# A change to a kernel

A Trainium2 kernel in Tile. Each change is traced through the code before it is run; then its result is given, and at the end why.

## The inputs

From the reference program:

~~~python
kernel_name = 'mk_gnn_preln_d2_gnn_r16_0e59d2'
~~~

The reference program's inputs, by name, type and shape:

~~~text
x: float32 [3125, 256]
src: int32 [103125]
dst: int32 [103125]
edge_type_8: int32 [103125]
L0_gnn_W0: float32 [8, 256, 256]
L0_gnn_b0: float32 [256]
L0_gnn_W1: float32 [8, 256, 256]
L0_gnn_b1: float32 [256]
L1_gnn_W_nb: float32 [256, 256]
L1_gnn_b_nb: float32 [256]
L1_gnn_W_self: float32 [256, 256]
L1_gnn_b_self: float32 [256]
~~~

## The kernel

This version passes the check below. Parts that the changes do not touch are left out, as marked.

~~~python
import math
from contextlib import ExitStack
import concourse.bass as bass
import concourse.tile as tile
from concourse import mybir
from concourse._compat import with_exitstack
F32 = mybir.dt.float32
FR = mybir.dt.float32r
BF = mybir.dt.bfloat16
I32 = mybir.dt.int32
I16 = mybir.dt.int16
U8 = mybir.dt.uint8
AF = mybir.ActivationFunctionType
OP = mybir.AluOpType
AX = mybir.AxisListType
PSUM = bass.MemoryType.PSUM
DRAM = bass.MemoryType.DRAM
N = 3125
D = 256
R = 8
E = 103125
NT = 25
NP = NT * 128
NJ = 806
EP = NJ * 128
EPS = 1e-5
GN = 6
GC = 2
CAP = GC * 128
AB = 3
OT = 21 * GN
NG = 174 * AB
GW = NT * GN
GM = 128
NDA = 3
NDB = 3
SN = 2
SC = 3
NS = NDB * 128 // SN
NK = NT * R
SW = NK * SN
SQ = 32
ABOVE = 40.0
BELOW = 75.0
SHIFT = 10.0
TINY = 1e-36
ROUND = 12582912.0
BIG = 3.0e38
BLOCKS = [4, 4, 4, 4, 4, 2, 3]
GB = 14
AHEAD = 6
LAG = 5
SPLIT_A = 0.35
SPLIT_B = 0.45
SPLIT_L = 0.0
LATE = 100
AF_AHEAD = 4
def _slack(q):
    return 5.0 * math.sqrt(1e5 * max(q * (1.0 - q), 0.0)) / 33.0 + 4.0
def _chunk_range(j):
    e0, e1 = 128 * j, 128 * j + 127
    lo = e0 / 33.0 - _slack(e0 / E)
    hi = e1 / 33.0 + _slack(min(e1 / E, 1.0))
    return max(int(math.floor(lo)), 0), min(int(math.ceil(hi)), N)
JSA, JSB = (next(j for j in range(NJ) if _chunk_range(j)[1] >= 128 * n) for n in (NDA, NDB))
def _windows():
    ws = []
    j = JSA
    while j < NJ:
        lo, hi = _chunk_range(j)
        t = lo // 128
        pure = hi <= 128 * t + 127
        base = 128 * t if pure else min(lo, NP - 128)
        k = j
        while k < NJ and not (k > j and k == JSB):
# ... lines 76 to 78 left out
            k += 1
        ws.append((base, _chunk_range(k - 1)[1], j, k))
        j = k
    return ws
WINDOWS = _windows()
def _start_range(node):
    c = 33.0 * node
    q = min(c / E, 1.0)
    s = 5.0 * math.sqrt(1e5 * q * (1.0 - q)) + 64.0
    return max(int((c - s) // 128), 0), min(int((c + s) // 128) + 1, NJ)
GROUPS = [(GN * g, EP - CAP) for g in range(NG)] + [(SN * g, EP - 128) for g in range(NS)]
def _batches():
    out = []
    for g0, n, per, stride, size in ((0, NG, 2, 3, 29), (NG, NS, 4, 2, 32)):
        for a in range(0, n // per, size):
            b = min(size, n // per - a)
            lo, hi = [], []
            for i in range(b):
                for u in range(per):
                    j0, j1 = _start_range(GROUPS[g0 + (a + i) * per + u][0])
                    lo.append(j0 - stride * i)
                    hi.append(j1 - stride * i)
            out.append((g0 + a * per, b, per, stride, min(lo), max(hi) - min(lo)))
    return out
BATCHES = _batches()
PADC = 16
BASE = [128.0 * (j0 + stride * i) for _, b, per, stride, j0, _ in BATCHES for i in range(b) for _ in range(per)]
@with_exitstack
def gnn_kernel(ctx: ExitStack, tc, x, src_c, dst_c, et_c, src_r, dst_r, et_r, base, W0, b0, W1, b1,
               WnT, bn, WsT, bs, out):
    nc = tc.nc
    cst = ctx.enter_context(tc.tile_pool(name="cst", bufs=1))
    dr = ctx.enter_context(tc.tile_pool(name="dr", bufs=1, space=DRAM))
    tab0 = dr.tile([N, R * D], F32, name="tab0")
    tab1 = dr.tile([N, R * D], F32, name="tab1")
    pairs = dr.tile([EP, 3], F32, name="pairs")
    adj = dr.tile([NT, 128, NT * OT], BF, name="adj")
    sel = dr.tile([128, NDB * 128 // SQ, NK * SQ], U8, name="sel")
    x1d = dr.tile([NP, D], F32, name="x1d")
    hd = dr.tile([NP, D], F32, name="hd")
    sd = dr.tile([NP, D], F32, name="sd")
    nbd = dr.tile([NP, D], F32, name="nbd")
    xwd = dr.tile([NP, 2 * D], F32, name="xwd")
    def bcast(ap, n):
        return bass.AP(tensor=ap.tensor, offset=ap.offset, ap=[[0, 128], [1, n]])
    iota = cst.tile([128, 128], F32, name="iota")
    shf = cst.tile([128, 384], F32, name="shf")
    ident = shf[:, 128:256]
    shift = cst.tile([128, 1], F32, name="shift")
    ones = cst.tile([128, 128], F32, name="ones")
    idx = cst.tile([128, NJ], I32, name="idx")
    dwf = cst.tile([128, NJ], F32, name="dwf")
    starts = cst.tile([1, len(GROUPS)], I32, name="starts")
    tests = cst.tile([128, 4], F32, name="tests")
    fi = cst.tile([1, 1], I32, name="fi")
    bt0 = cst.tile([128, 2, D], F32, name="bt0")
    bt1 = cst.tile([128, 2, D], F32, name="bt1")
    bsn = cst.tile([128, 2, D], F32, name="bsn")
    def split(pool, src, shape, tag):
        hi = pool.tile(shape, FR, name=tag + "h", tag=tag + "h")
        lo = pool.tile(shape, FR, name=tag + "l", tag=tag + "l")
        nc.scalar.copy(hi, src)
        nc.vector.tensor_tensor(lo, src, hi, op=OP.subtract)
        return hi, lo
    def split_slow(pool, src, shape, tag):
        hi = pool.tile(shape, FR, name=tag + "h", tag=tag + "h")
        lo = pool.tile(shape, FR, name=tag + "l", tag=tag + "l")
        nc.scalar.copy(hi, src)
        yield 0
        nc.vector.tensor_tensor(lo, src, hi, op=OP.subtract)
        return hi, lo
    def transposes(pt, h):
        for k in range(2):
            nc.tensor.transpose(pt[:, 128 * k:128 * k + 128], h[:, 128 * k:128 * k + 128], ident)
        return pt[:, 0:256].rearrange("p (k d) -> p k d", k=2)
    def products_in(ps, hT, W, c0, c1):
        th, tl = hT
        wh, wl = W
        for k in range(2):
            for i, (a, b) in enumerate(((th, wh), (th, wl), (tl, wh))):
                nc.tensor.matmul(ps, a[:, k, :], b[:, k, c0:c1], start=k == 0 and i == 0, stop=k == 1 and i == 2)
            yield 0.65
    def run(gen):
        for _ in gen:
            pass
    def stats(pool, xt, mv):
        st = pool.tile([128, 6], F32, name="st", tag="st")
        nc.vector.bn_stats(st, xt)
        nc.vector.bn_aggr(mv, st)
    def scales(pool, mv, n):
        va = pool.tile([128, n, 1], F32, name="va", tag=f"va{n}")
        nc.vector.tensor_scalar(va, mv[:, :, 1:2], EPS, None, op0=OP.add)
        rs = pool.tile([128, n, 1], F32, name="rs", tag=f"rs{n}")
# ... lines 172 to 174 left out
        er = pool.tile([128, n, 1], F32, name="er", tag=f"er{n}")
        nc.vector.tensor_tensor(er, rs, va, op=OP.mult)
        nc.vector.tensor_tensor(er, er, rs, op=OP.mult)
        nc.vector.tensor_scalar(er, er, -0.5, 1.5, op0=OP.mult, op1=OP.add)
        nc.vector.tensor_tensor(rs, rs, er, op=OP.mult)
        nm = pool.tile([128, n, 1], F32, name="nm", tag=f"nm{n}")
        nc.vector.scalar_tensor_tensor(nm, mv[:, :, 0:1], -1.0, rs, op0=OP.mult, op1=OP.mult)
        yield 0
        return rs, nm
    def layernorm_relu(pool, xt, h):
        mv = pool.tile([128, 1, 2], F32, name="mv", tag="mv")
        stats(pool, xt, mv[:, 0, :])
        yield 0
        rs, nm = yield from scales(pool, mv, 1)
        nc.scalar.activation(h, xt, AF.Relu, bias=nm[:, 0, :], scale=rs[:, 0, :])
        yield 0
    def weights(pool, raws, W, eng, parts):
        hi = pool.tile([128, 2, R * D], FR, name="Wh", tag="Wh")
        lo = pool.tile([128, 2, R * D], FR, name="Wl", tag="Wl")
        for r in range(R):
            c = slice(D * r, D * r + D)
            raw = []
            def load(raw=raw, r=r):
                raw.append(raws.tile([128, 2, D], F32, name="raww", tag="traw", bufs=3))
                eng.dma_start(raw[0], W[r].rearrange("(k i) o -> i k o", k=2))
            def part(raw=raw, c=c):
                nc.scalar.copy(hi[:, :, c], raw[0])
                nc.vector.tensor_tensor(lo[:, :, c], raw[0], hi[:, :, c], op=OP.subtract)
            parts.append((load, part))
        return hi, lo
    def weights_sn(pool, raws):
        hi = pool.tile([128, 2, 2 * D], FR, name="Sh", tag="Sh")
        lo = pool.tile([128, 2, 2 * D], FR, name="Sl", tag="Sl")
        for k in range(2):
            raw = raws.tile([128, 2, D], F32, name="rawsn", tag="traw", bufs=3)
            nc.sync.dma_start(raw[:, 0, :], WsT[128 * k:128 * k + 128, :])
            nc.sync.dma_start(raw[:, 1, :], WnT[128 * k:128 * k + 128, :])
            rw = raw.rearrange("p a o -> p (a o)")
            nc.scalar.copy(hi[:, k, :], rw)
            nc.vector.tensor_tensor(lo[:, k, :], rw, hi[:, k, :], op=OP.subtract)
        return hi, lo
    slots = []
    def acquire():
        while not slots:
            yield 0
        return slots.pop(0)
    def fresh(pool):
        def get():
            yield from ()
            return pool.tile([128, 512], F32, name="psT", tag="psT")
        return get
    gate = {"n": 0}
    def relation_rows(wk, get, put, hT, W, bt, tab, t, depth=3, eng=nc.scalar):
        p = min(128, N - 128 * t)
        done = None
        for q in range(R // 2):
# ... lines 231 to 235 left out
            pre = wk.tile([128, 512], F32, name="pre", tag="pre")
# ... lines 237 to 239 left out
            row = wk.tile([128, 512], F32, name="row", tag="row", bufs=depth)
# ... lines 241 to 248 left out
    per = main.enter_context(tc.tile_pool(name="per", bufs=1))
    bld = ExitStack()
    pb = bld.enter_context(tc.tile_pool(name="pb", bufs=1, side="right"))
    iotw = pb.tile([128, SW, SC], I16, name="iotw")
    iota2 = pb.tile([128, GW, AB * GC], I16, name="iota2")
    gbase = pb.tile([128, NG, 2], I16, name="gbase")
    sbase = pb.tile([128, NS, 2], F32, name="sbase")
    acnt = per.tile([128, NG // AB], F32, name="acnt")
    scnt = per.tile([128, NS], F32, name="scnt")
    nodeg = per.tile([128, NT], F32, name="nodeg")
    gbuf = [per.tile([128, D + 2], F32, name=f"g{i}") for i in range(GB)]
    def constants():
        for g in gbuf:
            nc.gpsimd.memset(g[:, D:D + 2], 1.0)
        nc.gpsimd.memset(shift, SHIFT)
        nc.gpsimd.iota(iotw, pattern=[[1, SW], [0, SC]], base=0, channel_multiplier=0)
        nc.gpsimd.iota(iota2, pattern=[[1, GW], [0, AB * GC]], base=0, channel_multiplier=0)
        nc.gpsimd.memset(gbase, 0.0)
        for g in range(0, NG, GM):
            nc.gpsimd.iota(gbase[:, g:min(g + GM, NG), 0], pattern=[[GW, min(GM, NG - g)]], base=0,
                           channel_multiplier=0)
        nc.gpsimd.memset(sbase, 0.0)
        nc.gpsimd.iota(sbase[:, :, 1], pattern=[[SW, NS]], base=0, channel_multiplier=0,
                       allow_small_or_imprecise_dtypes=True)
    with ExitStack() as es:
        w0 = es.enter_context(tc.tile_pool(name="w0", bufs=1))
        xk = es.enter_context(tc.tile_pool(name="xk", bufs=4))
        wk = es.enter_context(tc.tile_pool(name="wk0", bufs=3))
        sm = es.enter_context(tc.tile_pool(name="sm0", bufs=4))
        pp = es.enter_context(tc.tile_pool(name="prep", bufs=1))
        p_tp = es.enter_context(tc.tile_pool(name="p_tp0", bufs=2, space=PSUM))
        p_T = es.enter_context(tc.tile_pool(name="p_T0", bufs=5, space=PSUM))
        p_f = es.enter_context(tc.tile_pool(name="p_f", bufs=1, space=PSUM))
        dif = pp.tile([128, 384], F32, name="dif")
        nc.gpsimd.iota(dif, pattern=[[1, 384]], base=-128, channel_multiplier=-1,
                       allow_small_or_imprecise_dtypes=True)
        nc.vector.tensor_scalar(shf, dif, 0.0, None, op0=OP.is_equal)
        nc.gpsimd.memset(ones, 1.0)
        nc.gpsimd.iota(iota, pattern=[[1, 128]], base=0, channel_multiplier=0,
                       allow_small_or_imprecise_dtypes=True)
        XG = 4
        xts = {}
        mvs = {}
        coef = {}
        group = {t: (g, min(g + XG, NT)) if t else (0, 1) for g in range(1, NT, XG) for t in range(g, g + XG)}
        group[0] = (0, 1)
        def load_x(t0):
            t1 = group[t0][1]
            xg = xk.tile([128, XG, D], F32, name="xg", tag="xg")
            nc.sync.dma_start(xg[:, :t1 - t0, :], x[128 * t0:128 * t1, :].rearrange("(t p) d -> p t d", p=128))
            for t in range(t0, t1):
                xts[t] = xg[:, t - t0, :]
# ... lines 301 to 310 left out
        def measure(t):
            if t < NT:
                t0, t1 = group[t]
                if t == t0:
                    mvs[t0] = sm.tile([128, t1 - t0, 2], F32, name="mv", tag=f"mv{t1 - t0}")
                    if t > 0 and t1 < NT:
                        load_x(t1)
                stats(sm, xts[t], mvs[t0][:, t - t0, :])
                yield
                if t == t1 - 1:
                    coef[t0] = yield from scales(sm, mvs.pop(t0), t1 - t0)
        def normalize(t):
            if t < NT:
                t0 = group[t][0]
                rs, nm = coef[t0]
                hs[t] = wk.tile([128, D], F32, name="h", tag="h")
                nc.scalar.activation(hs[t], xts.pop(t), AF.Relu, bias=nm[:, t - t0, :], scale=rs[:, t - t0, :])
        def transpose_h(t):
            return transposes(p_tp.tile([128, 512], F32, name="pt", tag="tp"), hs.pop(t))
        ints = {}
        for nm in ("d", "s", "e", "dr", "sr", "er"):
            ints[nm] = pp.tile([128, NJ], I32, name="i" + nm)
        stb = pp.tile([1, len(GROUPS)], F32, name="stb")
        dcp = pp.tile([128, PADC + NJ + PADC], I16, name="dcp")
        dcf = pp.tile([128, NJ], F32, name="dcf")
        scr = pp.tile([128, NJ], F32, name="scr")
        nodes = pp.tile([128, len(GROUPS)], I16, name="nodes")
        cnt = pp.tile([128, len(GROUPS)], F32, name="cnt")
        pr = pp.tile([128, NJ, 3], F32, name="pr")
        t1 = pp.tile([128, NJ], F32, name="t1")
        t2 = pp.tile([128, NJ], F32, name="t2")
        t3 = pp.tile([128, NJ], F32, name="t3")
        t4 = pp.tile([128, NJ], F32, name="t4")
        fs = {nm: pp.tile([128, NJ], F32, name="f" + nm) for nm in ("dr", "sr", "er")}
        def load_edges():
            for nm, srcd in (("d", dst_c), ("s", src_c), ("e", et_c), ("dr", dst_r), ("sr", src_r), ("er", et_r)):
                nc.sync.dma_start(ints[nm], srcd)
            nc.sync.dma_start(stb, base)
            for bt, lb in ((bt1, (b1, b1)), (bsn, (bs, bn))):
                for k in range(2):
                    nc.sync.dma_start(bt[:, k, :], bcast(lb[k], D))
        def quotient(q, v, n):
            nc.gpsimd.tensor_scalar(q, v, 1.0 / n, (n - 1) / (2.0 * n), op0=OP.mult, op1=OP.subtract)
            nc.gpsimd.tensor_scalar(q, q, ROUND, ROUND, op0=OP.add, op1=OP.subtract)
        def affine(o, v, m, w):
            nc.gpsimd.tensor_scalar(t4, v, float(m), None, op0=OP.mult)
            nc.gpsimd.tensor_tensor(o, t4, w, op=OP.add)
        def keys():
            for nm in ("dr", "sr", "er"):
                nc.gpsimd.tensor_copy(fs[nm], ints[nm])
            quotient(t1, fs["sr"], 128)
            quotient(t2, fs["dr"], GN)
            quotient(t3, t2, GM)
            affine(pr[:, :, 1], t1, -128, fs["sr"])
            affine(t2, t2, GW - GN, fs["dr"])
            affine(t2, t3, -GW * GM, t2)
            affine(pr[:, :, 0], t1, GN, t2)
            quotient(t2, fs["dr"], SN)
            affine(t2, t2, SW - SN, fs["dr"])
            affine(t3, t1, R, fs["er"])
            affine(pr[:, :, 2], t3, SN, t2)
            nc.gpsimd.dma_start(pairs.rearrange("(p j) k -> p (j k)", p=128), pr.rearrange("p j k -> p (j k)"))
        def prepare():
            nc.vector.tensor_copy(dcp[:, PADC:PADC + NJ], ints["d"])
            yield
            nc.vector.tensor_copy(dcf, ints["d"])
            yield
            nc.vector.scalar_tensor_tensor(idx, ints["s"], 8.0, ints["e"], op0=OP.mult, op1=OP.add)
            yield
            for i, (lo, hi, j0, j1) in enumerate(WINDOWS):
                nc.vector.tensor_scalar(dwf[:, j0:j1], dcf[:, j0:j1], float(lo), None, op0=OP.subtract)
                if i % 6 == 5:
                    yield
            yield
            mm = pp.tile([128, 4], F32, name="mm")
            nc.vector.tensor_reduce(mm[:, 0:1], dwf[:, JSA:], AX.X, OP.max)
            yield
            nc.vector.tensor_reduce(mm[:, 1:2], dwf[:, JSA:], AX.X, OP.min)
            nc.vector.tensor_scalar(mm[:, 1:2], mm[:, 1:2], -1.0, 127.0, op0=OP.mult, op1=OP.add)
            yield
            for k, (j, n) in enumerate(((JSA, NDA), (JSB, NDB))):
                nc.vector.tensor_reduce(mm[:, 2 + k:3 + k], dcf[:, :j], AX.X, OP.max)
                nc.vector.tensor_scalar(mm[:, 2 + k:3 + k], mm[:, 2 + k:3 + k], 128.0 * (n - 1), None, op0=OP.subtract)
            nc.vector.tensor_reduce(tests[:, 0:1], mm, AX.X, OP.max)
            yield
            nc.vector.tensor_scalar(scr, dcf, 128.0 * NDB, None, op0=OP.is_lt, op1=OP.add, accum_out=tests[:, 1:2])
            yield
            for g, b, per, stride, j0, w in BATCHES:
                cmp = pp.tile([128, 1792], BF, name="cmp", tag="cmp", bufs=2)
                cv = cmp[:, :b * per * w].rearrange("p (b u w) -> p b u w", b=b, u=per)
                win = dcp[:, PADC + j0:PADC + j0 + 1]
                win = bass.AP(tensor=win.tensor, offset=win.offset, ap=[win.ap[0], [stride, b], [0, per], [1, w]])
                nv = nodes[:, g:g + b * per].rearrange("p (b u) -> p b u", b=b)
                nc.vector.tensor_tensor(cv, win, nv[:, :, :, None].to_broadcast([128, b, per, w]), op=OP.is_lt)
                yield
                nc.vector.tensor_reduce(cnt[:, g:g + b * per], cv.rearrange("p b u w -> p (b u) w"), AX.X, OP.add)
                yield
            for g0, g1 in ((0, 300), (300, NG), (NG, NG + NS)):
                pc = p_f.tile([1, 512], F32, name="pc", tag="pf")
                nc.tensor.matmul(pc[:, :g1 - g0], ones[:, 0:1], cnt[:, g0:g1], start=True, stop=True)
                yield
                nc.vector.tensor_tensor(stb[:, g0:g1], stb[:, g0:g1], pc[:, :g1 - g0], op=OP.add)
                nc.vector.tensor_scalar(starts[:, g0:g1], stb[:, g0:g1], float(GROUPS[g0][1]), 0.0,
                                        op0=OP.min, op1=OP.max)
                yield
        prep = prepare()
# ... lines 417 to 425 left out
        for t in range(NT):
# ... lines 427 to 429 left out
            for q in range(R // 2):
# ... lines 431 to 447 left out
                if t == 0 and q == 3:
                    load_edges()
                    constants()
                    nc.gpsimd.memset(dcp[:, :PADC], -1.0)
                    nc.gpsimd.memset(dcp[:, PADC + NJ:], 32767.0)
                    for g0, g1, step in ((0, NG, GN), (NG, NG + NS, SN)):
                        nc.gpsimd.iota(nodes[:, g0:g1], pattern=[[step, g1 - g0]], base=0, channel_multiplier=0)
                    keys()
                if t >= 2 and q % 2 == 1:
                    next(prep, None)
            run(norm)
            run(rows)
        run(prep)
    lay = main.enter_context(ExitStack())
    op_ = lay.enter_context(tc.tile_pool(name="oh", bufs=AHEAD + 4))
    wv = lay.enter_context(tc.tile_pool(name="wv", bufs=2))
    wk = lay.enter_context(tc.tile_pool(name="wk", bufs=2))
    sm = lay.enter_context(tc.tile_pool(name="sm", bufs=4))
    gs = lay.enter_context(tc.tile_pool(name="gs", bufs=3))
    ps_ = main.enter_context(tc.tile_pool(name="ps", bufs=1, space=PSUM))
    bank = [ps_.tile([128, 512], F32, name=f"bank{i}") for i in range(6)]
    dbank = [ps_.tile([128, 512], F32, name=f"dbank{i}") for i in range(2)]
    SUMS = bank[2:4]
    urgent = []
    later = []
    clock = {"credit": 0.0}
    def advance(queue):
        for g in list(queue):
            try:
                clock["credit"] -= next(g)
            except StopIteration:
                queue.remove(g)
    def drain(queue):
        while queue:
            tick()
    def tick():
        clock["credit"] = min(clock["credit"] + 1.0, 1.2)
        advance(urgent)
        while later and clock["credit"] > 0:
            head = later[:1]
            advance(head)
            if not head:
                later.pop(0)
    def aggregate(tab, wid, nd, js, frac, wsum, begin, done, after):
        tv = tab.rearrange("n (r o) -> (n r) o", o=D)
        wins = [w for w in WINDOWS if w[2] >= js]
        spans = [[t for t in range(nd, NT) if lo <= min(128 * t + 127, N) and hi >= 128 * t] for lo, hi, _, _ in wins]
        writes = {t: sum(t in s for s in spans) for t in range(nd, NT)}
        left = dict(writes)
# ... lines 497 to 504 left out
        def gather(j):
            if j < NJ:
                nc.gpsimd.indirect_dma_start(
                    out=gbuf[j % GB][:, 0:D], out_offset=None, in_=tv,
                    in_offset=bass.IndirectOffsetOnAxis(ap=idx[:, j:j + 1], axis=0))
        def one_hot(j):
            if j < NJ:
                hot[j] = op_.tile([128, 128], FR, name="oh", tag="oh")
                nc.vector.tensor_scalar(hot[j], iota, dwf[:, j:j + 1], None, op0=OP.is_equal)
        def upper(j):
            if j < NJ and cut[j]:
                gh = gs.tile([128, D + 2], FR, name="gh", tag="gh")
                nc.scalar.copy(gh[:, :wid], gbuf[j % GB][:, :wid])
                halves[j] = [gh]
        def lower(j):
            if j < NJ and cut[j]:
                gl = gs.tile([128, D], FR, name="gl", tag="gl")
                nc.vector.tensor_tensor(gl, gbuf[j % GB][:, 0:D], halves[j][0][:, 0:D], op=OP.subtract)
                halves[j].append(gl)
        copied = set()
        busy = {}
        open_ = set()
        def enter(t):
            while busy.get(t % 2, t) != t:
                yield 0
            if t % 2 not in busy:
                busy[t % 2] = t
                begin(t)
        def leave(t):
            left[t] -= 1
            if not left[t]:
                urgent.append(done(t, SUMS[t % 2], lambda t=t: busy.pop(t % 2)))
        fresh_ = set(range(nd, NT))
        def first_of(t):
            new = t in fresh_
            fresh_.discard(t)
            return new
        def window(w, pw):
# ... lines 543 to 546 left out
            wt = wv.tile([128, D + 2], F32, name="wt", tag="wt")
# ... lines 548 to 566 left out
        turn = []
        for w, (lo, hi, j0, j1) in enumerate(wins):
            pure = spans[w] == [lo // 128] and lo % 128 == 0
            if pure:
# ... lines 571 to 574 left out
            else:
                pw = wsum[len(turn) % 2]
                while len(turn) >= 2 and turn[-2] not in copied:
                    tick()
                turn.append(w)
            for j in range(j0, j1):
                gather(j + LAG)
                upper(j + 3)
                lower(j + 2)
                one_hot(j + AHEAD)
                oh = hot.pop(j)
                new = j == j0 if not pure else first_of(t)
                end = j == j1 - 1 and not (pure and left[t] > 1)
                if j in halves:
                    gh, gl = halves.pop(j)
# ... lines 590 to 599 left out
            else:
                urgent.append(window(w, pw))
        drain(urgent)
    def ramp(points):
        def due(j):
            for (a, x), (b, y) in zip(points, points[1:]):
                if j < b:
                    return x + (y - x) * max(j + 1 - a, 0) / (b - a)
            return points[-1][1]
        return due
    def paced(gen, due, n, state):
        while state[0] < n * due and state[0] <= n:
            state[0] += 1
            c = next(gen, None)
            if c is None:
                state[0] = n + 1
            else:
                clock["credit"] -= c
    def dense(dn, tab, nd, done):
# ... lines 619 to 624 left out
        def load(i):
            if i < len(units):
                u, q = units[i]
                p = min(128, N - 128 * u)
                if q == 0:
                    sraw[u] = dn.tile([128, nq, R, SQ], U8, name="sraw", tag="sraw")
                    nc.sync.dma_start(sraw[u].rearrange("p a k d -> p a (k d)"),
                                      sel[:, :nq, R * SQ * u:R * SQ * (u + 1)])
                raw[i] = dn.tile([128, 2, D], F32, name="traw", tag="traw", bufs=3)
                nc.sync.dma_start(raw[i][:p].rearrange("p k o -> p (k o)"),
                                  tab[128 * u:128 * u + p, 512 * q:512 * q + 512])
        def stage(i, step):
            if i >= len(units):
                return
            u, q = units[i]
            p = min(128, N - 128 * u)
            if step == 0:
                th = dn.tile([128, 2, D], FR, name="dth", tag="dth")
                nc.scalar.copy(th[:p], raw[i][:p])
                fr[i] = [th]
            elif step == 1:
                sf = dn.tile([128, 2, n], FR, name="dsf", tag="dsf")
# ... lines 647 to 649 left out
            elif step == 2:
                tl = dn.tile([128, 2, D], FR, name="dtl", tag="dtl")
                nc.vector.tensor_tensor(tl[:p], raw.pop(i)[:p], fr[i][0][:p], op=OP.subtract)
                fr[i].append(tl)
            else:
                load(i + 3)
# ... lines 656 to 674 left out
    DPIECES = 6 + 4 * (NT * R // 2) + 1
    with ExitStack() as es:
        rw = es.enter_context(tc.tile_pool(name="rw", bufs=2))
        w1 = es.enter_context(tc.tile_pool(name="w1", bufs=1))
        dn = es.enter_context(tc.tile_pool(name="dn", bufs=2))
        ag = es.enter_context(tc.tile_pool(name="ag", bufs=2))
        ab = es.enter_context(tc.tile_pool(name="ab", bufs=2))
# ... lines 682 to 687 left out
        def fetch(kind, n):
            size, c, g0, top = (SC, 1, NG, NS) if kind == "s" else (AB, GC, 0, NG)
            while ahead[kind] < min(n, top):
                g = ahead[kind]
                m = min(size, top - g)
                ahead[kind] += m
                pg = ag.tile([128, size, c, 3], F32, name="pg" + kind, tag="pg" + kind, bufs=5)
                fetched[kind, g // size] = pg
                _, sts = nc.values_load_multi_w_load_instructions(
                    starts[0:1, g0 + g:g0 + g + m], engines=[mybir.EngineType.SP], min_val=0,
                    max_val=GROUPS[g0 + g][1], skip_runtime_bounds_check_because="clamped on chip to this range")
                for i, st in enumerate(sts):
                    nc.sync.dma_start(pg[:, i].rearrange("p c k -> p (c k)"),
                                      pairs[bass.ds(st, 128 * c), :].rearrange("(p c) k -> p (c k)", c=c))
        def selection():
            hot = {}
            prep_ = {}
            def one_hots(b, step):
                if SC * b >= NS:
                    return
                n = min(SC, NS - SC * b)
                g = SC * b
                if step == 0:
                    fetch("s", g + 4 * SC)
                    pg = fetched.pop(("s", b))
                    vf = ag.tile([128, SC, 2], F32, name="vf", tag="vf")
                    nc.vector.tensor_tensor(vf[:, :n], pg[:, :n, 0, 1:3], sbase[:, g:g + n], op=OP.subtract)
                    vi = ag.tile([128, 2, SC], I16, name="vi", tag="vi")
                    nc.vector.tensor_scalar(vi[:, :, :n], vf[:, :n].rearrange("p g k -> p k g"), -1.0, float(SW),
                                            op0=OP.max, op1=OP.min)
                    ol = ag.tile([128, 128, SC], BF, name="ols", tag="ols")
                    nc.vector.tensor_tensor(ol[:, :, :n], iotw[:, 0:128, :n],
                                            vi[:, None, 0, :n].to_broadcast([128, 128, n]), op=OP.is_equal)
                    prep_[b] = (ol, vi)
                else:
                    ol, vi = prep_.pop(b)
                    ov = ag.tile([128, SW, SC], BF, name="ovs", tag="ovs")
# ... lines 725 to 737 left out
            for g in range(NS + 3):
# ... lines 739 to 742 left out
                if 0 < g <= NS:
                    q, r = divmod(g - 1, SQ // SN)
                    if r == 0:
                        sq = ab.tile([128, NK, SQ], U8, name="sq", tag="sq")
# ... lines 747 to 760 left out
        SPIECES = NS + 7
        def adjacency():
# ... lines 763 to 769 left out
            def one_hots(b, step):
                if b >= last:
                    return
                if step == 0:
                    fetch("a", AB * (b + 4))
                    pg = fetched.pop(("a", b))
                    vi = ag.tile([128, 2, AB, GC], I16, name="via", tag="via")
                    nc.vector.tensor_tensor(vi.rearrange("p k a c -> p a c k"), pg[:, :, :, 0:2],
                                            gbase[:, AB * b:AB * b + AB, None, :].to_broadcast([128, AB, GC, 2]),
                                            op=OP.subtract)
                    vi = vi.rearrange("p k a c -> p k (a c)")
                    ol = ag.tile([128, 128, AB * GC], BF, name="ola", tag="ola")
# ... lines 782 to 784 left out
                else:
                    ol, vi = prep_.pop(b)
                    ov = ag.tile([128, GW, AB * GC], BF, name="ova", tag="ova")
# ... lines 788 to 796 left out
            for b in range(last + 1):
# ... lines 798 to 801 left out
                if b > 0:
                    t, r = divmod(b - 1, per_t)
                    if r == 0:
                        at = ab.tile([128, NT, OT], BF, name="at", tag="at")
                        if t == NT - 1:
                            for u in range(NT):
                                nc.gpsimd.memset(at[:, u, GN * AB * (last - b + 1):], 0.0)
                    w = GN * AB
                    nc.scalar.activation(at[:, :, w * r:w * r + w].rearrange("p u (i d) -> p i u d", i=AB),
                                         ps.rearrange("p (i u d) -> p i u d", i=AB, d=GN),
                                         AF.Copy, accum_out=acnt[:, b - 1:b])
                    if r == per_t - 1 or b == last:
                        if t < nrow:
                            yield 0
                            pn = bank[5]
                            for u in range(0, NT, 4):
                                m = min(4, NT - u)
                                nc.tensor.matmul(pn[0:2, :m * OT], onesr, at[:, u:u + m, :].rearrange("p u d -> p (u d)"),
                                                 start=u == 0, stop=u + m == NT)
                            yield 1.5
                            nc.vector.tensor_reduce(drow[:, OT * t:OT * t + OT],
                                                    pn[0:1, :4 * OT].rearrange("p (u d) -> p d u", u=4), AX.X, OP.add)
                        store = [(t, h, at) for h in range(5)]
                one_hots(b + 1, 0)
# ... lines 826 to 843 left out
        APIECES = 2 * NG // AB + 2 * nrow + 16
        drow = per.tile([1, nrow * OT], F32, name="drow")
        onesr = per.tile([128, 2], BF, name="onesr")
        nc.vector.tensor_copy(onesr, ones[:, 0:2])
        def after_a(t, pc, free):
# ... lines 849 to 851 left out
            h1 = wk.tile([128, D], F32, name="h", tag="h")
# ... lines 853 to 860 left out
            hT = yield from split_slow(wk, pt, [128, 2, 128], "hT")
            slots.append(slot)
            yield 0
            yield from relation_rows(rw, acquire, slots.append, hT, W1s, bt1, tab1, t)
            gate["n"] -= 1
        def dense_rows(pd):
            hi = rw.tile([128, 2, NDA * 128], FR, name="dh", tag="dh", bufs=1)
            lo = rw.tile([128, 2, NDA * 128], FR, name="dl", tag="dl", bufs=1)
            for c in range(2):
                nc.scalar.copy(hi[:, c, :], pd[c])
            def gen():
                yield 0
                for c in range(2):
                    nc.vector.tensor_tensor(lo[:, c, :], pd[c], hi[:, c, :], op=OP.subtract)
                slots.append(dbank[0])
                yield 0
                for t in range(NDA):
                    c = slice(128 * t, 128 * t + 128)
                    yield from relation_rows(rw, acquire, slots.append, (hi[:, :, c], lo[:, :, c]), W1s, bt1, tab1, t)
            urgent.append(gen())
        slots.append(bank[4])
        gens = {"s": selection(), "a": adjacency(), "d": dense(dn, tab0, NDA, dense_rows)}
        cnts = {"s": [0], "a": [0], "d": [0]}
        jd = JSA + 150
        pace_s = ramp([(JSA, 0.0), (jd - 4, 1.0)])
        pace_d = ramp([(jd, 0.0), (NJ - 60, 1.0)])
        pace_a = ramp([(jd - 10, 0.0), (NJ - 20, 1.0)])
        def frac_a(j):
            return 0.0 if j < jd else SPLIT_A if j < NJ - LATE else SPLIT_L
        def after_chunk_a(j):
            if parts and j >= JSA + 4 and (j - JSA) % 3 == 0:
                parts.pop(0)[1]()
                if len(parts) >= 3:
                    parts[2][0]()
            if j < jd:
                paced(gens["s"], pace_s(j), SPIECES, cnts["s"])
            else:
                paced(gens["d"], pace_d(j), DPIECES, cnts["d"])
            paced(gens["a"], pace_a(j), APIECES, cnts["a"])
        aggregate(tab0, D + 2, NDA, JSA, frac_a, bank[0:2], lambda t: None, after_a,
                  after_chunk_a)
        for k in "sad":
            run(gens[k])
    bld.close()
    big = main.enter_context(tc.tile_pool(name="big", bufs=1))
    tbl = main.enter_context(tc.tile_pool(name="tbl", bufs=2))
    ek = main.enter_context(tc.tile_pool(name="ek", bufs=2))
    aq = main.enter_context(tc.tile_pool(name="aq", bufs=4))
    slots[:] = [bank[4]]
    wsum = [bank[0][:, 0:D], bank[0][:, D:]]
    JOBS = [bank[1], bank[5]]
    dns = ExitStack()
    dn = dns.enter_context(tc.tile_pool(name="dnb", bufs=2))
    Wsn = weights_sn(big, dn)
    acc = big.tile([128, NT, 512], F32, name="acc")
    M0 = big.tile([128, D], F32, name="M0")
    bsm = big.tile([128, D], F32, name="bsm")
    smax = big.tile([128, D], F32, name="smax")
    smin = big.tile([128, D], F32, name="smin")
    first = [sum(BLOCKS[:i]) for i in range(len(BLOCKS))]
    block_of = [i for i, n in enumerate(BLOCKS) for _ in range(n)]
    final = len(BLOCKS) - 1
    tabs = {}
# ... lines 924 to 927 left out
    def runs(us):
        out_ = []
        for i, u in enumerate(us):
            if out_ and out_[-1][0] + out_[-1][2] == u:
                out_[-1][2] += 1
            else:
                out_.append([u, i, 1])
        return out_
    def partial(b, av, po, fresh):
        th, tl = tabs[b]
        n = BLOCKS[b]
        for u in range(n):
            nc.tensor.matmul(po[:OT], av[:, u, :], th[:, u, :], start=fresh and u == 0, stop=False)
            nc.tensor.matmul(po[:OT], av[:, u, :], tl[:, u, :], start=False, stop=u == n - 1)
            yield 0.43
    def jobs(b):
        loaded = {}
        def load(t):
            if t < NT:
                a = aq.tile([128, max(BLOCKS), OT], BF, name="a", tag="a")
                loaded[t] = a
                for u, i, n in runs(members[b]):
                    nc.sync.dma_start(a[:, i:i + n, :].rearrange("p a b -> p (a b)"),
                                      adj[t, :, OT * u:OT * (u + n)])
        def convert(t):
            if t < NT:
                a = aq.tile([128, max(BLOCKS), OT], FR, name="ar", tag="ar", bufs=3)
                nc.scalar.copy(a[:, :BLOCKS[b], :], loaded[t][:, :BLOCKS[b], :])
                loaded[t] = a
# ... lines 957 to 975 left out
    def begin_b(t):
        xin[t] = wk.tile([128, D], F32, name="xt", tag="xt", bufs=4)
        nc.sync.dma_start(xin[t], x[128 * t:128 * t + 128, :])
    def after_b(t, get, free=None):
# ... lines 980 to 982 left out
        rows = slice(128 * t, 128 * t + 128)
        p = min(128, N - 128 * t)
        x1 = wk.tile([128, D], F32, name="x1", tag="x1")
        if callable(get):
# ... lines 987 to 989 left out
            nc.vector.tensor_tensor(x1, pc, xin.pop(t), op=OP.add)
            slots.append(slot)
        else:
            nc.vector.tensor_tensor(x1, get[:, 0:D], xin.pop(t), op=OP.add)
            free()
        h = wk.tile([128, D], F32, name="h", tag="h")
# ... lines 996 to 1001 left out
        xw = wk.tile([128, 2, D], F32, name="xw", tag="xw")
        nc.vector.scalar_tensor_tensor(xw[:, 0, :], h, nodeg[:, t:t + 1], x1, op0=OP.mult, op1=OP.add)
        yield 0.22
        hT = yield from split_slow(wk, pt, [128, 2, 128], "hT")
        slots.append(slot)
        yield 0
        slot = yield from acquire()
# ... lines 1009 to 1014 left out
        if i == 0:
            while prog["jobs"] < b - 1:
                yield 0
            tabs[b] = [tbl.tile([128, max(BLOCKS), 512], FR, name=n, tag=n) for n in ("th", "tl")]
        while b not in tabs:
            yield 0
        members[b].append(t)
        th, tl = tabs[b]
        sn = wk.tile([128, 2, D], F32, name="sn", tag="sn")
        s, nb = sn[:, 0, :], sn[:, 1, :]
        ex = ek.tile([128, 512], F32, name="ex", tag="ex")
        if pos == 0:
            nc.vector.tensor_tensor(s, ps[:, 0:D], bsn[:, 0, :], op=OP.add)
            pm = transposes(bank[5], s)
            mcol = ek.tile([128, 2], F32, name="mcol", tag="mcol")
            nc.vector.tensor_reduce(mcol, pm, AX.X, OP.max)
            for k in range(2):
                nc.vector.tensor_scalar(ex[:, 128 * k:128 * k + 128], ident, mcol[:, k:k + 1], None, op0=OP.mult)
            pM = bank[1][:, 0:D]
            nc.tensor.matmul(pM, ones, ex[:, 0:D], start=True, stop=True)
            nc.scalar.copy(M0, pM)
            nc.vector.tensor_tensor(bsm, bsn[:, 0, :], M0, op=OP.subtract)
        nc.vector.tensor_tensor(ex[:, 0:D], ps[:, 0:D], bsm, op=OP.add)
        nc.vector.tensor_scalar(ex[:, 0:D], ex[:, 0:D], ABOVE, None, op0=OP.min)
        nc.vector.tensor_tensor(sn, ps.rearrange("p (k o) -> p k o", k=2), bsn, op=OP.add)
        slots.append(slot)
        yield 0
        nc.scalar.activation(ex[:, 0:D], ex[:, 0:D], AF.Exp, bias=shift)
        yield 0
        nc.vector.tensor_tensor(ex[:, D:], ex[:, 0:D], h, op=OP.mult)
        nc.scalar.copy(th[:, i, 0:D], ex[:, 0:D])
        yield 0
        nc.scalar.copy(th[:, i, D:], ex[:, D:])
        nc.vector.tensor_tensor(tl[:, i, 0:D], ex[:, 0:D], th[:, i, 0:D], op=OP.subtract)
        yield 0
        nc.vector.tensor_tensor(tl[:, i, D:], ex[:, D:], th[:, i, D:], op=OP.subtract)
        ready[b] += 1
        if ready[b] == BLOCKS[b] and b < final:
            later.append(jobs(b))
        yield 0
        wf = wk.tile([128, 2, D], F32, name="wf", tag="wf", bufs=1)
        nc.vector.tensor_tensor(wf[:, 0, :], nb, M0, op=OP.add)
        nc.vector.tensor_tensor(wf[:, 1, :], nb, M0, op=OP.add)
        nc.vector.tensor_tensor(wf[:, 0, :], wf[:, 0, :], wf[:, 1, :], op=OP.subtract)
        yield 0
        nc.scalar.activation(xw[:, 1, :], wf[:, 0, :], AF.Exp)
# ... lines 1061 to 1063 left out
        else:
            nc.vector.tensor_tensor(smax[:p], smax[:p], s[:p], op=OP.max)
            nc.vector.tensor_tensor(smin[:p], smin[:p], s[:p], op=OP.min)
        yield 0
        nc.sync.dma_start(xwd[rows, :], xw.rearrange("p k o -> p (k o)"))
        gate["n"] -= 1
    def dense_b(pd):
        dsb = dn.tile([128, 2, 128 * NDB], F32, name="dsb", tag="dsf")
        for c in range(2):
            nc.scalar.copy(dsb[:, c, :], pd[c])
        slots.append(dbank[0])
        JOBS.append(dbank[1])
        def get(t, slot):
            for c in range(2):
                nc.tensor.transpose(slot[:, 128 * c:128 * c + 128], dsb[:, c, 128 * t:128 * t + 128], ident)
            return slot[:, 0:D]
        def gen():
            for t in range(NDB):
                begin_b(t)
                yield 0
                yield 0
                yield from after_b(t, lambda slot: get(t, slot))
        urgent.append(gen())
    gd = dense(dn, tab1, NDB, dense_b)
    cd = [0]
# ... lines 1089 to 1093 left out
    def load_final(t):
        if t < NT:
            a = tq.tile([128, nf, OT], BF, name="af", tag="af", bufs=AF_AHEAD)
            for u, i, m in frun:
                nc.sync.dma_start(a[:, i:i + m].rearrange("p a b -> p (a b)"), adj[t, :, OT * u:OT * (u + m)])
            xw = tq.tile([128, 2, D], F32, name="xws", tag="xws", bufs=AF_AHEAD + 2)
            nc.sync.dma_start(xw[:OT].rearrange("p k o -> p (k o)"), xwd[OT * t:OT * t + OT, :])
            loads[t] = (a, xw)
    def convert_final(t):
        if t < NT:
            a = tq.tile([128, nf, OT], FR, name="afr", tag="afr", bufs=3)
            nc.scalar.copy(a, loads[t][0])
            loads[t] = (a, loads[t][1])
    def after_chunk_b(j):
        nonlocal tq
        paced(gd, pace_b(j), DPIECES, cd)
        if j == NJ - 20:
            dns.close()
            tq = main.enter_context(tc.tile_pool(name="tq", bufs=4))
            for t in range(AF_AHEAD):
                load_final(t)
    aggregate(tab1, D, NDB, JSB, lambda j: SPLIT_B, wsum, begin_b, after_b, after_chunk_b)
    def verdict():
        v = ek.tile([128, 2, D], F32, name="v2", tag="ex")
        nc.vector.scalar_tensor_tensor(v[:, 0, :], smax, ABOVE, M0, op0=OP.subtract, op1=OP.subtract)
        yield 0
        nc.vector.scalar_tensor_tensor(v[:, 1, :], M0, BELOW, smin, op0=OP.subtract, op1=OP.subtract)
        yield 0
        nc.vector.tensor_reduce(tests[:, 2:3], v, AX.XY, OP.max)
        yield 0
        tot = ek.tile([128, 2], F32, name="tot", tag="tot")
# ... lines 1125 to 1136 left out
        f = ek.tile([1, 4], F32, name="f", tag="f")
# ... lines 1138 to 1150 left out
    def finish_tile(t, num, den, xz):
        p = min(OT, N - OT * t)
        nc.gpsimd.tensor_tensor(num[:OT], num[:OT], den[:OT], op=OP.mult)
        nc.gpsimd.tensor_tensor(num[:OT], num[:OT], xz[:OT], op=OP.add)
        nc.sync.dma_start(out[OT * t:OT * t + p, :], num[:p])
# ... lines 1156 to 1159 left out
    for t in range(NT):
# ... lines 1161 to 1167 left out
        num = tq.tile([128, D], F32, name="num", tag="num", bufs=4)
        nc.scalar.copy(num[:OT], po[:OT, D:])
        den = tq.tile([128, D], F32, name="den", tag="den", bufs=4)
# ... lines 1171 to 1183 left out
    with tc.If(fv < 1):
        with ExitStack() as es:
            gl = es.enter_context(tc.tile_pool(name="gl", bufs=2))
            ga = es.enter_context(tc.tile_pool(name="ga", bufs=1))
            sm = es.enter_context(tc.tile_pool(name="smg", bufs=4))
            p_g = es.enter_context(tc.tile_pool(name="p_g", bufs=2, space=PSUM))
            p_T = es.enter_context(tc.tile_pool(name="p_Tg", bufs=2, space=PSUM))
            tbank = lambda: p_T.tile([128, 512], F32, name="psT", tag="psT")
# ... lines 1192 to 1197 left out
            dci = ga.tile([128, NJ], I32, name="dci")
            nc.sync.dma_start(dci, dst_c)
            dcf = ga.tile([128, NJ], F32, name="dcfg")
            nc.vector.tensor_copy(dcf, dci)
            def aggregate_any(tab):
                tv = tab.rearrange("n (r o) -> (n r) o", o=D)
                acc = ga.tile([128, NT, D], F32, name="accg", tag="accg")
                nc.vector.memset(acc, 0.0)
                with tc.For_i(0, NJ, 1) as j:
                    ix = gl.tile([128, 1], I32, name="ix", tag="ix")
                    nc.vector.tensor_copy(ix, idx[:, bass.ds(j, 1)])
                    dd = gl.tile([128, 1], F32, name="dd", tag="dd")
                    nc.vector.tensor_copy(dd, dcf[:, bass.ds(j, 1)])
                    g = gl.tile([128, D], F32, name="gg", tag="gg")
# ... lines 1212 to 1214 left out
                    for t in range(NT):
                        dt_ = gl.tile([128, 1], F32, name="dt_", tag="dt_")
                        nc.vector.tensor_scalar(dt_, dd, float(128 * t), None, op0=OP.subtract)
                        oh = gl.tile([128, 128], F32, name="ohg", tag="ohg")
                        nc.vector.tensor_scalar(oh, iota, dt_, None, op0=OP.is_equal)
                        ps = p_g.tile([128, D], F32, name="psg", tag="psg")
# ... lines 1221 to 1228 left out
            for t in range(NT):
                rows = slice(128 * t, 128 * t + 128)
                xt = gl.tile([128, D], F32, name="xt", tag="xt")
# ... lines 1232 to 1234 left out
                h = gl.tile([128, D], F32, name="h", tag="h")
# ... lines 1236 to 1240 left out
                sn = gl.tile([128, 2, D], F32, name="sn", tag="sn")
# ... lines 1242 to 1244 left out
        with ExitStack() as es:
            g1 = es.enter_context(tc.tile_pool(name="g1", bufs=1))
            g2 = es.enter_context(tc.tile_pool(name="g2", bufs=2))
            p_g = es.enter_context(tc.tile_pool(name="p_g1", bufs=4, space=PSUM))
            iots = g1.tile([128, NP], F32, name="iots")
            nc.gpsimd.iota(iots, pattern=[[1, NP]], base=0, channel_multiplier=0,
                           allow_small_or_imprecise_dtypes=True)
            scf = g1.tile([128, NJ], F32, name="scf")
            dgf = g1.tile([128, NJ], F32, name="dgf")
            for dst_f, src_d in ((scf, src_c), (dgf, dst_c)):
                raw = g1.tile([128, NJ], I32, name="rawi", tag="rawi")
                nc.sync.dma_start(raw, src_d)
                nc.vector.tensor_copy(dst_f, raw)
            A = g1.tile([128, NP], F32, name="A")
            nb = g1.tile([128, D], F32, name="nbg")
            mx = g1.tile([128, D], F32, name="mxg")
            den = g1.tile([128, D], F32, name="deng")
            num = g1.tile([128, D], F32, name="numg")
            RB = 25
            def rows(src_d, r, tag):
                v = g1.tile([128, RB, D], F32, name=tag, tag=tag)
                nc.sync.dma_start(v.rearrange("p r d -> p (r d)"),
                                  src_d.rearrange("(b r) d -> b (r d)", r=RB)[bass.ds(r, 1), :].to_broadcast([128, RB * D]))
                return v
            def counts(r):
                c = g2.tile([128, RB], F32, name="cb", tag="cb")
                nc.vector.tensor_copy(c, A[:, bass.ds(r * RB, RB)])
                return c
            for t in range(NT):
                nc.vector.memset(A, 0.0)
                with tc.For_i(0, NJ, 1) as j:
                    sc = g2.tile([128, 1], F32, name="sc", tag="sc")
                    nc.vector.tensor_copy(sc, scf[:, bass.ds(j, 1)])
                    dc = g2.tile([128, 1], F32, name="dc", tag="dc")
                    nc.vector.tensor_scalar(dc, dgf[:, bass.ds(j, 1)], float(128 * t), None, op0=OP.subtract)
                    od = g2.tile([128, 128], BF, name="od", tag="od")
                    nc.vector.tensor_scalar(od, iota, dc, None, op0=OP.is_equal)
                    os_ = g1.tile([128, NP], BF, name="os_", tag="os_")
                    nc.vector.tensor_scalar(os_, iots, sc, None, op0=OP.is_equal)
                    for c0 in range(0, NP, 512):
                        c1 = min(c0 + 512, NP)
                        ps = p_g.tile([128, 512], F32, name="psn", tag="psn")
# ... lines 1287 to 1292 left out
                with tc.For_i(0, N // RB, 1) as r:
# ... lines 1294 to 1299 left out
                    red = g2.tile([128, D], F32, name="red", tag="red")
# ... lines 1301 to 1304 left out
                with tc.For_i(0, N // RB, 1) as r:
# ... lines 1306 to 1313 left out
                    red = g2.tile([128, D], F32, name="red", tag="red")
# ... lines 1315 to 1319 left out
                x1 = g1.tile([128, D], F32, name="x1g", tag="x1g")
                nc.sync.dma_start(x1, x1d[128 * t:128 * t + 128, :])
                hh = g1.tile([128, D], F32, name="hhg", tag="hhg")
# ... lines 1323 to 1331 left out
_ORDER = ["x", "src_c", "dst_c", "et_c", "src_r", "dst_r", "et_r", "base", "W0", "b0", "W1", "b1", "WnT", "bn", "WsT", "bs"]
def layout(x, src, dst, edge_type_8, L0_gnn_W0, L0_gnn_b0, L0_gnn_W1, L0_gnn_b1,
           L1_gnn_W_nb, L1_gnn_b_nb, L1_gnn_W_self, L1_gnn_b_self):
    import numpy as np
    def pad(v, fill):
        r = np.full((EP,), fill, dtype=v.dtype)
        r[:E] = v
        return r
# ... lines 1340 to 1345 left out
    T = lambda v: np.ascontiguousarray(np.asarray(v).T)
# ... lines 1347 to 1352 left out
def kernel(**inputs):
# ... lines 1354 to 1358 left out
    args = [nc.dram_tensor(f"in_{k}_dram", arrays[f"in_{k}_dram"].shape,
                           mybir.dt.from_np(arrays[f"in_{k}_dram"].dtype), kind="ExternalInput").ap()
            for k in _ORDER]
    args.append(nc.dram_tensor("out_0_dram", (N, D), F32, kind="ExternalOutput").ap())
# ... lines 1363 to 1367 left out
~~~

## The check

Each version is built for the chip and then run in the instruction-level simulator with its race detector on. The run must end, and the outputs must be finite and agree with the reference within bounds. A version can fail by a data race, a semaphore race, a deadlock, NaN or inf, wrong values, a read of memory that it has not written, or a refusal by the build. The simulator fills memory that was never written with NaN and refuses most reads of bytes that still belong to an earlier tile. Tile gives a tile its slot at its first write; tiles of one tag take their slots in the order in which the code first writes them, while other ready work may be reordered; a deadlock over slots is found when the kernel is built.

## Change 1, to the kernel above

~~~diff
--- before.py
+++ after.py
@@ -130,6 +130,7 @@
     dwf = cst.tile([128, NJ], F32, name="dwf")
     starts = cst.tile([1, len(GROUPS)], I32, name="starts")
     tests = cst.tile([128, 4], F32, name="tests")
+    mm = cst.tile([128, 4], F32, name="mm")
     fi = cst.tile([1, 1], I32, name="fi")
     bt0 = cst.tile([128, 2, D], F32, name="bt0")
     bt1 = cst.tile([128, 2, D], F32, name="bt1")
@@ -370,6 +371,8 @@
             affine(t3, t1, R, fs["er"])
             affine(pr[:, :, 2], t3, SN, t2)
             nc.gpsimd.dma_start(pairs.rearrange("(p j) k -> p (j k)", p=128), pr.rearrange("p j k -> p (j k)"))
+            for lo, hi, j0, j1 in WINDOWS:
+                nc.gpsimd.tensor_scalar(dwf[:, j0:j1], dcf[:, j0:j1], float(lo), None, op0=OP.subtract)
         def prepare():
             nc.vector.tensor_copy(dcp[:, PADC:PADC + NJ], ints["d"])
             yield
@@ -377,21 +380,9 @@
             yield
             nc.vector.scalar_tensor_tensor(idx, ints["s"], 8.0, ints["e"], op0=OP.mult, op1=OP.add)
             yield
-            for i, (lo, hi, j0, j1) in enumerate(WINDOWS):
-                nc.vector.tensor_scalar(dwf[:, j0:j1], dcf[:, j0:j1], float(lo), None, op0=OP.subtract)
-                if i % 6 == 5:
-                    yield
-            yield
-            mm = pp.tile([128, 4], F32, name="mm")
-            nc.vector.tensor_reduce(mm[:, 0:1], dwf[:, JSA:], AX.X, OP.max)
-            yield
-            nc.vector.tensor_reduce(mm[:, 1:2], dwf[:, JSA:], AX.X, OP.min)
-            nc.vector.tensor_scalar(mm[:, 1:2], mm[:, 1:2], -1.0, 127.0, op0=OP.mult, op1=OP.add)
-            yield
             for k, (j, n) in enumerate(((JSA, NDA), (JSB, NDB))):
                 nc.vector.tensor_reduce(mm[:, 2 + k:3 + k], dcf[:, :j], AX.X, OP.max)
                 nc.vector.tensor_scalar(mm[:, 2 + k:3 + k], mm[:, 2 + k:3 + k], 128.0 * (n - 1), None, op0=OP.subtract)
-            nc.vector.tensor_reduce(tests[:, 0:1], mm, AX.X, OP.max)
             yield
             nc.vector.tensor_scalar(scr, dcf, 128.0 * NDB, None, op0=OP.is_lt, op1=OP.add, accum_out=tests[:, 1:2])
             yield
@@ -885,9 +876,18 @@
         pace_s = ramp([(JSA, 0.0), (jd - 4, 1.0)])
         pace_d = ramp([(jd, 0.0), (NJ - 60, 1.0)])
         pace_a = ramp([(jd - 10, 0.0), (NJ - 20, 1.0)])
+        def spread():
+            nc.vector.tensor_reduce(mm[:, 0:1], dwf[:, JSA:], AX.X, OP.max)
+            yield 0
+            nc.vector.tensor_reduce(mm[:, 1:2], dwf[:, JSA:], AX.X, OP.min)
+            yield 0
+            nc.vector.tensor_scalar(mm[:, 1:2], mm[:, 1:2], -1.0, 127.0, op0=OP.mult, op1=OP.add)
+            nc.vector.tensor_reduce(tests[:, 0:1], mm, AX.X, OP.max)
         def frac_a(j):
             return 0.0 if j < jd else SPLIT_A if j < NJ - LATE else SPLIT_L
         def after_chunk_a(j):
+            if j == JSA + 20:
+                urgent.append(spread())
             if parts and j >= JSA + 4 and (j - JSA) % 3 == 0:
                 parts.pop(0)[1]()
                 if len(parts) >= 3:
~~~

### Trace

1. The diff, hunk by hunk.
 - Constants: a new `mm`, [128, 4] F32, in pool `cst` (bufs=1), 16 bytes per partition before padding. The old `mm` lived in `pp`.
 - `keys()`: after the `pairs` DMA, a loop over `WINDOWS` issues `nc.gpsimd.tensor_scalar(dwf[:, j0:j1], dcf[:, j0:j1], ...)`. It touches `dwf` (`cst`) and `dcf` (`pp`).
 - `prepare()`: the VectorE `dwf` loop goes, along with the old `mm` tile, the max and min reduces into columns 0 and 1, the -1/127 scaling, the final reduce into `tests[:, 0:1]`, and several yields. Columns 2 and 3 of `mm` are still written.
 - Layer 0 scope: a new generator `spread()` on VectorE reads `dwf[:, JSA:]`, writes `mm[:, 0:2]`, then writes `tests[:, 0:1]`.
 - `after_chunk_a`: at `j == JSA + 20`, `urgent.append(spread())`.
 No PSUM bank and no hand-written semaphore is touched.

2. The new `mm`. Its writers are `mm[:, 2 + k:3 + k]` for k = 0, 1 in `prepare()` (columns 2 and 3), and `spread()` (columns 0 and 1). Is any column unwritten when `nc.vector.tensor_reduce(tests[:, 0:1], mm, AX.X, OP.max)` reads all four? `run(prep)` finishes `prepare()` before `aggregate` begins, so columns 2 and 3 are written. `spread()` writes columns 0 and 1 earlier in its own body. All four are covered. The tile is in `cst`, which outlives the `pp` pool, so no freed bytes are read.

3. Does `spread()` run at all? `_chunk_range(j)[1] >= 384` gives JSA. At j = 92, e1 = 11903, e1/33 = 360.7, q is about 0.115, the slack is about 5·101/33 + 4 = 19.3, and hi is about 381. At j = 93 or 94, hi reaches 384. JSA is therefore near 93, and JSA + 20 near 113. The loop `for j in range(j0, j1)` over the windows with `w[2] >= js` runs up to 805. The exact call site of `after` is in left-out lines of `aggregate`, but the existing `after_chunk_a` relies on the same j argument to switch at `jd = JSA + 150`. The generator yields only zeros, which suits `clock["credit"] -= next(g)`, and `drain(urgent)` closes `aggregate`. It is complete before `verdict()`, the printed user of `tests`, which is created after both aggregations.

4. Operands of the moved subtraction. `dwf` and `dcf` are both [128, 806] F32 in SBUF, the scalar is an immediate, and the engine is GpSimd. The Trainium skill's PSUM page bars GpSimd from PSUM only, and neither operand is there. `quotient` already issues `nc.gpsimd.tensor_scalar` on F32 with immediates. The values are integers below 2^24, so the results would be exact. The dtype and form are legal.

5. Coverage of `dwf`. `_windows()` starts at `j = JSA` and continues with `j = k` until NJ, so the windows tile [JSA, 806). The reads `dwf[:, JSA:]` and `dwf[:, j:j + 1]` for j from js lie inside that range, as before. The destination columns are the same as in the removed loop.

6. Who writes `dcf`, the source of the new instructions? The printed writers: `nc.vector.tensor_copy(dcf, ints["d"])` in `prepare()`, and nothing else for this tile. The later `dcf = ga.tile([128, NJ], F32, name="dcfg")` is another tile, in the fallback branch. `keys()` itself converts only `for nm in ("dr", "sr", "er")` into `fs[nm]`, and `fs` has no "d" entry. So `keys()` depends on the copy in `prepare()`.

7. Is that copy traced before `keys()`? The order of calls by hand:
 - `prep = prepare()` only creates the generator. Its body does not start there.
 - Trip t = 0, q = 3: `load_edges()`, `constants()`, the two `dcp` memsets, the `nodes` iotas, `keys()`. Inside `keys()` the last statements are now the `dwf` subtractions reading `dcf`.
 - The test below, `if t >= 2 and q % 2 == 1`, is false at t = 0 and t = 1.
 - Trip t = 2, q = 1: the first `next(prep, None)` emits `tensor_copy(dcp[...], ints["d"])` and yields.
 - Trip t = 2, q = 3: the second `next` emits `tensor_copy(dcf, ints["d"])`.
 The write of `dcf` is thus traced two tiles of the outer loop after the read.

8. Could a left-out line (417 to 425, 427 to 429 or 431 to 447) advance `prep` earlier? The first body statement of `prepare()` reads `ints["d"]`, and the printed writer of that tile is `nc.sync.dma_start(ints[nm], srcd)` inside `load_edges()`, called directly above `keys()` in the same `if`. Nothing between `load_edges()` and `keys()` in that block calls `next(prep)`. An earlier advance by hidden lines would have read `ints["d"]` before its load, which the starting version could not survive. `dcf` cannot have a valid value at the `keys()` call.

9. Could the scheduler move the later copy ahead of the subtraction? Dependencies come from the order in which accesses are traced. For `dcf` the subtraction comes first and the copy second, so the recorded relation is write-after-read: the copy is held behind the subtraction. No read-after-write edge exists from the copy to the subtraction. The removed VectorE loop had that edge, because it followed the copy inside `prepare()`. Its removal takes away the needed wait, and the new place creates the reverse one.

10. What does the first window read, then? Its source is `dcf[:, JSA:j1]`, columns from about 93, from a `pp` tile that no instruction has written. A tile gets its slot at its first write, so at this point `dcf` has none. If the build lets the access through, the bytes hold no data of this tile: NaN fill, or the remains of an earlier tile. NaN in `dwf` would make every `is_equal` one-hot false and spoil the sums, but the read itself is met first. It is ordered rather than unordered, so it is not primarily a race.

11. Remaining places. The last window ending at 806 repeats the same fault. The remaining `dcf` users in `prepare()`, the `dcf[:, :j]` reduces and the `scr` comparison, follow the copy and are sound. The `dwf` readers, `one_hot(j)` and `spread()`, come long after their writers in trace order. Dropping yields from `prepare()` only makes it end sooner, and `run(prep)` flushes the rest. The space change is one small padded tile moved between pools, too little to matter.

12. Weighing. The only fault found is the read of `dcf` in `keys()` before its sole writer has been traced. It holds on every schedule, since the trace order fixes it. The less likely form is a stop in the build, because a tile without a slot is read and its later write waits on that read, which might be classed as a refusal or a cycle. The forecast is a failure as a read of never-written memory.

Verdict before the run: it reads memory that it has not written, or goes out of bounds (chance of passing: 2 in 100).

### Result

The version read memory that it had not written, or went out of bounds.

~~~text
RuntimeError: Attempt to read data for sbuf tensor dcf_164 (id: 56) accessed memory that's uninitialized
~~~

## Trying a fix

Step 7 found this fault: the message's `dcf_164`, an sbuf tensor with id 56, is the `dcf` that the added loop in `keys()` reads before its only copy. That copy has to precede the loop, so it moves into `keys()`, where `ints["d"]` is already loaded.

~~~diff
--- before.py
+++ after.py
@@ -358,4 +358,5 @@
             nc.gpsimd.tensor_tensor(o, t4, w, op=OP.add)
         def keys():
+            nc.gpsimd.tensor_copy(dcf, ints["d"])
             for nm in ("dr", "sr", "er"):
                 nc.gpsimd.tensor_copy(fs[nm], ints[nm])
@@ -376,6 +377,4 @@
         def prepare():
             nc.vector.tensor_copy(dcp[:, PADC:PADC + NJ], ints["d"])
-            yield
-            nc.vector.tensor_copy(dcf, ints["d"])
             yield
             nc.vector.scalar_tensor_tensor(idx, ints["s"], 8.0, ints["e"], op0=OP.mult, op1=OP.add)
~~~

The copy is now traced before every reader of `dcf`, on GpSimd as for `fs`, so the subtractions, the reduces and `scr` all wait for written data. `dwf` is complete before the aggregation. One yield fewer leaves `prepare()` in order, and `run(prep)` still finishes it. Space stays as in the failing version. The risks left are the untested `spread()` and a left-out use of `mm` or `tests`; both look small. Chance of passing: 90 in 100.

The patched version passed the check.

The patched version passed, without a run on a chip: the copy ahead of the subtractions clears the message, and the patch cures the fault. The change keeps its GpSimd loop in `keys()` and its `spread()`. Given up is the VectorE copy of `dcf`, whose VectorE readers now wait for GpSimd. The dropped yield was not tested alone, and the run does not show which kernel branch ran.

## Why change 1 failed

The deciding rule, that trace order gives the dependency, comes from the code and Tile's tracking. Before the change, the subtraction stood in `prepare()` after the copy, and that order protected it. A chip (not run) would compute `dwf` from leftover SBUF bytes, so the one-hots would be wrong. Whether `tests` would always send the run to the fallback, whose printed lines do not read `dwf`, is not printed.

The trace in hindsight. The forecast was right. Step 7 decided it, with step 6 naming the printed writer. Recounted, JSA is 93, since hi is 381 at j = 92 and 384 at j = 93, so JSA + 20 is 113, in line with step 3. Step 10's open alternative, and step 12's doubt that the build might refuse or find a cycle, are settled: the failure is a read of uninitialized bytes. Step 8 met left-out lines by inference from the load of `ints["d"]`; the result agrees. Step 3 rested on the hidden call of `after`; the patched version, with `spread()` unchanged, passed. No second fault showed.

To carry over. When a computation moves from a lazily advanced generator into a function called directly, list the tiles it reads and find the loop trip at which each writer is traced; the textual order of the function bodies says nothing about it.
